# A change to a kernel

A Trainium2 kernel in raw Bass for eight cores. Each change is traced through the code before it is run; then its result is given, and at the end why.

## The inputs

From the reference program:

~~~python
kernel_name = 'mk_seq_postln_d1_jaxref_1024_2a9ca1'
def setup_inputs(seed: int = 0):
    np.random.seed(seed)
    _w = jnp.asarray
    def _L0_attn_setup():
        import jax, jax.numpy as jnp
        import numpy as np
        key = jax.random.key(seed)
        k_u, k_wl, k_b, k_c = jax.random.split(key, 4)
        B_, T, D, N = (4, 4096, 1024, 256)
        u = jax.random.normal(k_u, (B_, T, D), dtype=jnp.float32)
        Wl = jax.random.normal(k_wl, (N, D), dtype=jnp.float32) * 0.02
        bl = jnp.full((N,), 2.0, dtype=jnp.float32)
        xav_b = 0.5 * np.sqrt(6.0 / (D + N))
        Wb = jax.random.uniform(k_b, (N, D), dtype=jnp.float32, minval=-xav_b, maxval=xav_b)
        xav_c = 0.5 * np.sqrt(6.0 / (N + D))
        Wc = jax.random.uniform(k_c, (D, N), dtype=jnp.float32, minval=-xav_c, maxval=xav_c)
        Dp = jnp.zeros((D,), dtype=jnp.float32)
        return {'u': u, 'Wl': Wl, 'bl': bl, 'Wb': Wb, 'Wc': Wc, 'Dp': Dp}
    _L0_attn_in = _L0_attn_setup()
    def _L0_ffn_setup():
        import jax, jax.numpy as jnp
        import numpy as np
        DIM = 1024
        HIDDEN = 3072
        SCALE = 1.0 / 127.0
        def _dequant(w_int, dtype):
            return w_int.astype(dtype) * jnp.asarray(SCALE, dtype)
        key = jax.random.key(seed)
        k_x, k_g, k_u, k_d = jax.random.split(key, 4)
        x = jax.random.normal(k_x, (4, 2048, DIM), dtype=jnp.float32)
        w_gate = jax.random.randint(k_g, (HIDDEN, DIM), -127, 128, dtype=jnp.int32)
        w_up = jax.random.randint(k_u, (HIDDEN, DIM), -127, 128, dtype=jnp.int32)
        w_down = jax.random.randint(k_d, (DIM, HIDDEN), -127, 128, dtype=jnp.int32)
        return {'x': x, 'w_gate': w_gate, 'w_up': w_up, 'w_down': w_down}
    _L0_ffn_in = _L0_ffn_setup()
    _d = {
        "L0_attn_u": _L0_attn_in["u"],
        "L0_attn_Wl": _L0_attn_in["Wl"],
        "L0_attn_bl": _L0_attn_in["bl"],
        "L0_attn_Wb": _L0_attn_in["Wb"],
        "L0_attn_Wc": _L0_attn_in["Wc"],
        "L0_attn_Dp": _L0_attn_in["Dp"],
        "L0_ffn_w_gate": _L0_ffn_in["w_gate"],
        "L0_ffn_w_up": _L0_ffn_in["w_up"],
        "L0_ffn_w_down": _L0_ffn_in["w_down"],
    }
    _x0 = _d["L0_attn_u"]
    _d["L0_attn_u"] = jax.random.normal(jax.random.fold_in(jax.random.key(seed), 1), (4, 4096, 1024), dtype=_x0.dtype)
    del _x0
    return _d
~~~

## The kernel

This version passes the check below. Parts that the changes do not touch are left out, as marked.

~~~python
import contextlib
import numpy as np
import concourse.bass as bass
import concourse.mybir as mybir
from concourse.bass_utils import run_bass_kernel_spmd
F32 = mybir.dt.float32
BF16 = mybir.dt.bfloat16
F16 = mybir.dt.float16
I32 = mybir.dt.int32
AF = mybir.ActivationFunctionType
OP = mybir.AluOpType
P = 128
# ... lines 13 to 18 left out
SCALE = float(np.float32(1.0 / 127.0))
# ... lines 20 to 36 left out
def build_nc():
    nc = bass.Bass("TRN2", target_bir_lowering=False)
    def ext(name, shape, dt):
        return nc.dram_tensor(name, shape, dt, kind="ExternalInput").ap()
# ... lines 41 to 51 left out
    xh_s = nc.dram_tensor("xh_s", [4, P, 3584], F16).ap()
    xl_s = nc.dram_tensor("xl_s", [4, P, 3584], BF16).ap()
    base = (nc.sbuf_base + 63) // 64 * 64
    size = {F32: 4, BF16: 2, F16: 2, I32: 4}
    def at(name, off, cols, dt):
        return nc.alloc_sbuf_tensor_at(name, [P, cols], dt, offset=base + off).ap()
    X0, GU = 0, 57344
    H0 = GU + 28672
    WD = H0 + 43008
    AC = WD + 28672
    WK = AC + 36864
    SM = WK + 14336
    x_hi = at("x_hi", X0, 4 * 3584, F16)
    x_lo = at("x_lo", X0 + 28672, 4 * 3584, BF16)
    wg_o = [at(f"wg_o{k}", GU + 14336 * k, 3584, F16) for k in range(2)]
    wu_o = [at(f"wu_o{k}", GU + 14336 * k + 7168, 3584, F16) for k in range(2)]
    wd_o = [at(f"wd_o{k}", WD + 7168 * k, 3584, F16) for k in range(4)]
    h_hi = [at(f"h_hi{k}", H0 + 14336 * k, 3584, F16) for k in range(3)]
    h_lo = [at(f"h_lo{k}", H0 + 14336 * k + 7168, 3584, BF16) for k in range(3)]
    acc = [at(f"acc{k}", AC + 4096 * k, 1024, F32) for k in range(9)]
    sg = [at(f"sg{k}", WK + 2048 * k, 512, F32) for k in range(4)]
    su = [at(f"su{k}", WK + 8192 + 2048 * k, 512, F32) for k in range(3)]
    wlb_f = at("wlb_f", X0, 4096, F32)
# ... lines 75 to 106 stand in the diff
    stat2 = at("stat2", SM + 896, 96, F32)
    mv2 = at("mv2", SM + 1280, 16, F32)
    sd2 = at("sd2", SM + 1344, 8, F32)
    rs2 = at("rs2", SM + 1376, 8, F32)
    nm2 = at("nm2", SM + 1408, 8, F32)
    with contextlib.ExitStack() as ctx:
        E = ctx.enter_context
        pp = [E(nc.psum_tensor(f"pp{i}", [P, 1024], F32)) for i in range(4)]
        def bank(i):
            return pp[i // 2][:, (i % 2) * 512:(i % 2 + 1) * 512]
        def sem(name):
            return E(nc.semaphore(name))
        g_init = sem("g_init")
        ld_w = [sem(f"ld_w{k}") for k in range(8)]
        ld_u = [sem(f"ld_u{k}") for k in range(4)]
        ld_f = [sem(f"ld_f{k}") for k in range(8)]
        ld_wc, ld_dp, ld_bl = sem("ld_wc"), sem("ld_dp"), sem("ld_bl")
        ld_r = [sem(f"ld_r{k}") for k in range(4)]
        ld_rx = [sem(f"ld_rx{k}") for k in range(4)]
        st_x = [sem(f"st_x{k}") for k in range(4)]
        act_wh, dve_wl, act_wc, dve_wc, act_dp = (
            sem("act_wh"), sem("dve_wl"), sem("act_wc"), sem("dve_wc"), sem("act_dp"))
# ... lines 129 to 136 stand in the diff
        st_xh, st_xl = sem("st_xh"), sem("st_xl")
        ld_g = [sem(f"ld_g{k}") for k in range(2)]
        ld_up = [sem(f"ld_up{k}") for k in range(2)]
        ld_d = [sem(f"ld_d{k}") for k in range(4)]
        pool_s, pool_d = sem("pool_s"), sem("pool_d")
        pe_gu, pe_dn = sem("pe_gu"), sem("pe_dn")
        act_s, dve_c, act_g, dve_m = sem("act_s"), sem("dve_c"), sem("act_g"), sem("dve_m")
        act_h, dve_l, dve_e, dve_s = sem("act_h"), sem("dve_l"), sem("dve_e"), sem("dve_s")
        ld_a = [sem(f"ld_a{k}") for k in range(8)]
        ld_x = [sem(f"ld_x{k}") for k in range(7)]
        dve_st2, act_sd2, dve_nm2, act_o = (
            sem("dve_st2"), sem("act_sd2"), sem("dve_nm2"), sem("act_o"))
        st_o = [sem(f"st_o{k}") for k in range(9)]
        block = E(nc.Block())
        def xop(t, piece, op, lo):
# ... lines 152 to 163 stand in the diff
            return ap.rearrange("p (d n) -> p d n", d=2)
        def xmov(lo, op, dc):
            v = (x_lo if lo else x_hi).rearrange("p (t c o d n) -> p t c o d n", t=2, c=2, o=7, d=2)
# ... lines 167 to 172 left out
        def _(e):
            def proj_mm(g, c, dc, k):
                row = (0, 2, 1, 3)[c]
# ... lines 176 to 182 left out
            def proj(g, c):
# ... lines 184 to 192 left out
                ins.then_inc(pe_p, 1)
            def y_block(t, b, pair):
# ... lines 195 to 206 stand in the diff
                    e.wait_ge(dve_r, 4 * t + b - 1)
                for dh in range(2):
                    k = 0
                    for a in range(2):
                        s = slice(a * 512 + b * P, a * 512 + (b + 1) * P)
                        w = slice(a * D + dh * 512, a * D + dh * 512 + 512)
                        for (st, wt) in [(s_hi, wc_hi), (s_lo, wc_hi), (s_hi, wc_lo)]:
                            ins = e.matmul(bank(2 * pair + dh), st[:, s], wt[:, w],
                                           start=(k == 0), stop=(k == 5))
                            k += 1
                ins.then_inc(pe_y, 1)
            def tr(t, h, pair):
                if h == 0:
                    e.wait_ge(act_x, 4 * t + 4)
                elif t == 3:
                    e.wait_ge(act_b, 12 + h)
                elif h >= 2:
                    e.wait_ge(act_b, 4 * t + h - 1)
                d0 = (h % 2) * 4 + (h // 2) * 2
                for dl in range(2):
                    for b in range(4):
                        ins = e.transpose(pp[pair][:, dl * 512 + b * P:dl * 512 + (b + 1) * P],
                                          rows[t][b][:, (d0 + dl) * P:(d0 + dl + 1) * P], id32)
                ins.then_inc(pe_tr, 1)
            for dc in range(DC):
# ... lines 232 to 235 left out
                for c in range(4):
                    ins = proj_mm(0, c, dc, 3 * dc)
                    if dc == DC - 1:
                        ins.then_inc(pe_p, 1)
# ... lines 240 to 256 left out
            def down(g, i):
# ... lines 258 to 264 left out
                if g == 0 and i < 2:
                    e.wait_ge(act_b, 16)
# ... lines 267 to 297 left out
            for n in range(2 * NQ):
                dl = 0
                for s in range(14):
# ... lines 301 to 307 left out
                    if n == 0 and s == 0:
                        e.wait_ge(act_xh, 16)
                        e.wait_ge(dve_xl, 16)
# ... lines 311 to 325 left out
                        e.wait_ge(act_s, 6 * n + 1 + up)
                    if k == 3:
# ... lines 328 to 334 stand in the diff
                        e.wait_ge(act_s, 6 * n + 5 + up)
                    if k == 6:
# ... lines 337 to 339 left out
                    for dc in range(4):
                        w = slice(wi * 512 + dc * P, wi * 512 + (dc + 1) * P)
                        for lo in (False, True):
                            ins = e.matmul(two(bank(bk)), wt[:, w], xmov(lo, xi, dc),
                                           start=(i == 0 and k in (0, 1, 3)),
# ... lines 345 to 354 stand in the diff
                            di += 1
                    if n == 2 * NQ - 1:
# ... lines 357 to 370 left out
        def _(e):
# ... lines 372 to 376 left out
            def uh(g, k):
                e.wait_ge(ld_u[k], 16 * g)
                if g >= 2:
                    e.wait_ge(pe_p, 4 * (g - 1))
                e.copy(out=u_hi[g % 2][:, k * 1024:(k + 1) * 1024], in_=ut[k]).then_inc(act_uh, 1)
            def sig(g, a):
                e.wait_ge(pe_p, 4 * g + 2 * a + 1)
                if g:
                    e.wait_ge(dve_scan, 2 * (g - 1) + a + 1)
                e.activation(out=lam[a], in_=bank(2 * a), func=AF.Sigmoid,
                             bias=bl_sb[:, a:a + 1], scale=1.0).then_inc(act_sig, 1)
            def state_hi(t, a):
                e.wait_ge(dve_scan, 2 * (NT + t) + a + 1)
                if t:
# ... lines 391 to 404 stand in the diff
                if t:
                    e.wait_ge(dve_xl, 8 * (t - 1) + 4 * piece + 3)
                e.copy(out=(b2 if side else b1)[piece], in_=pp[pair][:, :]).then_inc(act_b, 1)
            def xh_b(t, piece):
                e.wait_ge(act_b, 4 * t + 2 * piece + 2)
# ... lines 410 to 418 stand in the diff
            def xh_t(t, piece):
                e.wait_ge(dve_t, 4 * (2 * t + piece + 1))
                e.copy(out=xt_ops(t, piece, False), in_=tt).then_inc(act_xh, 1)
# ... lines 422 to 427 left out
            for g in range(NT):
# ... lines 429 to 433 left out
                if g == 1:
# ... lines 435 to 437 left out
                    e.add(out=dp1, in_=dp1, add=1.0).then_inc(act_dp, 1)
                sig(g, 1)
            e.wait_ge(g_init, 3)
            for t in range(NT):
# ... lines 442 to 451 left out
                if t >= 2:
                    xh_b(t - 2, 0)
                sig(g, 0)
                if t >= 2:
                    xh_t(t - 2, 0)
                if more:
                    uh(g + 1, 2)
                if t >= 2:
                    xh_b(t - 2, 1)
# ... lines 461 to 467 stand in the diff
                sig(g, 1)
            state_hi(NT - 1, 1)
            for h in range(4):
                b_copy(2, h, 2 + h % 2)
            def chain_copy(n, k, bk, dst):
                e.wait_ge(pe_gu, 14 * n + (1, 2, 5, 6, 9, 10)[k])
                if n:
                    e.wait_ge(dve_l, made(n - 1) + ((3, 4, 7, 7, 5, 7) if n <= NS
                                                    else (1, 1, 4, 4, 2, 2))[k])
                e.copy(out=dst, in_=bank(bk)).then_inc(act_s, 1)
            def silu(n, k):
                if k == 2:
                    e.wait_ge(pe_gu, 14 * n + 11)
                    if n:
                        e.wait_ge(dve_l, made(n - 1) + (5 if n <= NS else 3))
                    src = bank(0)
                else:
                    e.wait_ge(dve_c, 6 * n + (1, 3, 0, 5)[k])
                    src = sg[(0, 2, 3, 1)[k]]
                e.activation(out=sg[(0, 2, 3, 1)[k]], in_=src, func=AF.Silu, bias=0.0,
                             scale=SCALE).then_inc(act_g, 1)
            def hid_hi(n, op):
                if n < NS:
                    if op in (0, 1, 5):
                        e.wait_ge(dve_m, 4 * n + {0: 1, 1: 2, 5: 4}[op])
                    else:
                        e.wait_ge(dve_s, 4 * n + {2: 1, 4: 2, 3: 3, 6: 4}[op])
                    src = (sg[0], sg[2], su[0], su[2], sg[3], sg[1], su[1])[op]
                else:
                    e.wait_ge(dve_m, 4 * n + {0: 1, 1: 2, 2: 3, 5: 4}[op])
                    src = {0: sg[0], 1: sg[2], 2: sg[3], 5: sg[1]}[op]
# ... lines 499 to 506 stand in the diff
                a = acc[acc_of(0, i)]
                e.activation(out=a, in_=a, func=AF.Identity, bias=nm2[:, i:i + 1],
                             scale=rs2[:, i:i + 1]).then_inc(act_o, 1)
            def sqrt2(h):
                e.wait_ge(dve_st2, 12 * (h + 1))
                e.activation(out=sd2[:, 4 * h:4 * h + 4],
# ... lines 513 to 530 stand in the diff
                if n in (NQ + 1, NQ + 2):
                    sqrt2(n - NQ - 1)
# ... lines 533 to 571 stand in the diff
                a = acc[acc_of(1, i)]
                e.wait_ge(dve_st2, 24 + 3 * (tb + 1))
                e.activation(out=sd2[:, i:i + 1], in_=mv2[:, 2 * i + 1:2 * i + 2],
                             func=AF.Sqrt, bias=eps_sb[:, 0:1], scale=1.0).then_inc(act_sd2, 1)
                e.wait_ge(dve_nm2, 4 + 2 * (tb + 1))
                e.activation(out=a, in_=a, func=AF.Identity, bias=nm2[:, i:i + 1],
                             scale=rs2[:, i:i + 1]).then_inc(act_o, 1)
        @block.vector
        def _(e):
            def ul_first(dc):
                k, j = divmod(dc, 2)
                e.wait_ge(act_uh, dc + 1)
                e.tensor_tensor(out=u_lo[0][:, dc * 512:(dc + 1) * 512],
                                in0=ut[k][:, j * 512:(j + 1) * 512],
                                in1=u_hi[0][:, dc * 512:(dc + 1) * 512],
                                op=OP.subtract).then_inc(dve_ul, 1)
            def ul(g, k):
                c = slice(k * 1024, (k + 1) * 1024)
                e.wait_ge(act_uh, 4 * g + 4 + k + 1)
                e.tensor_tensor(out=u_lo[g % 2][:, c], in0=ut[k], in1=u_hi[g % 2][:, c],
                                op=OP.subtract).then_inc(dve_ul, 1)
            def scan(g, a):
                i = 2 * g + a + 1
                e.wait_ge(act_sig, i)
                e.wait_ge(pe_p, 4 * g + 2 * a + 2)
# ... lines 597 to 601 left out
                e.tensor_tensor_scan(out=st_[a][g % 2], data0=lam[a], data1=bank(2 * a + 1),
                                     initial=st_[a][(g - 1) % 2][:, 511:512] if g else 0.0,
                                     op0=OP.mult, op1=OP.add).then_inc(dve_scan, 1)
            def state_lo(t, a):
                e.wait_ge(act_sh, 2 * t + a + 1)
# ... lines 607 to 632 stand in the diff
                e.wait_ge(act_b, 4 * t + 2 * piece + 2)
                if v:
                    e.wait_ge(act_xh, v)
                    e.wait_ge(dve_xl, v)
                t1, t2, t3, t4 = [two(tt[:, k * 512:(k + 1) * 512]) for k in range(4)]
                b11, b12 = halves(b1[piece], 0), halves(b1[piece], 1)
                b21, b22 = halves(b2[piece], 0), halves(b2[piece], 1)
                e.tensor_tensor(out=t1, in0=b12, in1=b11, op=OP.subtract).then_inc(dve_t, 1)
                e.tensor_tensor(out=t3, in0=b22, in1=b12, op=OP.subtract).then_inc(dve_t, 1)
                e.wait_ge(dve_t, v + 1)
                e.tensor_tensor(out=t2, in0=b22, in1=t1, op=OP.subtract).then_inc(dve_t, 1)
                e.wait_ge(dve_t, v + 3)
# ... lines 645 to 652 stand in the diff
                                    in1=two(xop(t, piece, k, False)),
                                    op=OP.subtract).then_inc(dve_xl, 1)
            def xl_t(t, piece):
                e.wait_ge(act_xh, 4 * (2 * t + piece + 1))
                e.tensor_tensor(out=xt_ops(t, piece, True), in0=tt, in1=xt_ops(t, piece, False),
                                op=OP.subtract).then_inc(dve_xl, 1)
            for dc in range(DC):
                e.wait_ge(act_wh, dc + 1)
                c = slice(dc * 512, (dc + 1) * 512)
                e.tensor_tensor(out=wlb_lo[:, c], in0=wlb_f[:, c], in1=wlb_hi[:, c],
                                op=OP.subtract).then_inc(dve_wl, 1)
                ul_first(dc)
            for g in range(NT):
# ... lines 666 to 670 left out
                if g == 1:
                    e.wait_ge(act_wc, 1)
                    e.tensor_tensor(out=wc_lo, in0=wc_f, in1=wc_hi,
                                    op=OP.subtract).then_inc(dve_wc, 1)
                scan(g, 1)
            for t in range(NT):
# ... lines 677 to 679 left out
                if t >= 2:
                    sums(t - 2, 0)
                more = g + 1 < 2 * NT
                if more:
                    ul(g + 1, 0)
                    ul(g + 1, 1)
# ... lines 686 to 703 stand in the diff
                    xl_t(t - 2, 1)
                scan(g, 1)
            state_lo(NT - 1, 1)
            def chain_add(n, k):
                dst = (sg[0], su[0], sg[2], su[2], sg[1], su[1])[k]
                e.wait_ge(pe_gu, 14 * n + (7, 8, 9, 10, 13, 14)[k])
                e.wait_ge(act_s, 6 * n + (1, 2, 5, 6, 3, 4)[k])
                e.tensor_tensor(out=dst, in0=dst, in1=bank((4, 5, 2, 3, 2, 3)[k]),
                                op=OP.add).then_inc(dve_c, 1)
            def mult(n, k):
                g = sg[(0, 2, 3, 1)[k]]
                e.wait_ge(act_g, 4 * n + k + 1)
                if k == 2:
                    e.wait_ge(pe_gu, 14 * n + 12)
                    src = bank(1)
                else:
                    e.wait_ge(dve_c, 6 * n + (2, 4, 0, 6)[k])
                    src = su[(0, 2, 0, 1)[k]]
                e.scalar_tensor_tensor(out=g, in0=src, scalar=HK, in1=g, op0=OP.mult,
                                       op1=OP.mult).then_inc(dve_m, 1)
            def s1(n):
                e.wait_ge(dve_m, 4 * n + 3)
                e.tensor_tensor(out=su[0], in0=sg[3], in1=sg[0], op=OP.add).then_inc(dve_s, 1)
            def s3(n):
                e.tensor_tensor(out=sg[3], in0=sg[2], in1=sg[3], op=OP.subtract).then_inc(dve_s, 1)
            def s2(n):
                e.wait_ge(dve_s, 4 * n + 1)
                e.tensor_tensor(out=su[2], in0=su[0], in1=sg[2], op=OP.subtract).then_inc(dve_s, 1)
            def s4(n):
                e.wait_ge(dve_m, 4 * n + 4)
                e.wait_ge(dve_s, 4 * n + 3)
                e.tensor_tensor(out=su[1], in0=sg[1], in1=su[2], op=OP.subtract).then_inc(dve_s, 1)
            def hid_lo(n, op):
                if n < NS:
                    src = (sg[0], sg[2], su[0], su[2], sg[3], sg[1], su[1])[op]
                    e.wait_ge(act_h, made(n) + op + 1)
                else:
                    src = {0: sg[0], 1: sg[2], 2: sg[3], 5: sg[1]}[op]
                    e.wait_ge(act_h, made(n) + {0: 1, 1: 2, 2: 3, 5: 4}[op])
# ... lines 743 to 749 stand in the diff
            def add_to(m, half, b, dh, bk):
                i = 2 * b + half
                a = acc[acc_of(m, i)][:, dh * 512:(dh + 1) * 512]
                e.scalar_tensor_tensor(out=a, in0=bank(bk), scalar=OF, in1=a,
                                       op0=OP.mult, op1=OP.add).then_inc(dve_e, 1)
# ... lines 755 to 783 left out
            def norm2(h):
# ... lines 785 to 788 left out
                e.scalar_tensor_tensor(
                    out=nm2[:, c], in0=mv2.rearrange("p (b v) -> p b v", v=2)[:, c, 0],
                    scalar=-1.0, in1=rs2[:, c], op0=OP.mult, op1=OP.mult).then_inc(dve_nm2, 1)
            di = 0
            for n in range(2 * NQ):
                dl = 0
                for s in range(14):
                    p = n - 1
                    if n and p < NS:
# ... lines 798 to 804 left out
                        if s == 2:
                            hid_lo(p, 6)
                    elif n:
                        if s == 0:
                            hid_lo(p, 2)
                            mult(p, 3)
                        if s == 1:
                            hid_lo(p, 5)
                    if s == 6:
# ... lines 814 to 826 stand in the diff
                        mult(n, 2)
                        if n < NS:
                            s1(n)
                            s3(n)
                    if s == 12:
# ... lines 832 to 834 left out
                        if n < NS:
                            hid_lo(n, 2)
                    if s == 13:
                        chain_add(n, 5)
                    if n == 0:
                        if s == 0:
# ... lines 841 to 871 stand in the diff
                            di += 1
# ... lines 873 to 894 left out
            def finish2(tb):
# ... lines 896 to 899 left out
                e.scalar_tensor_tensor(out=nm2[:, i:i + 1], in0=mv2[:, 2 * i:2 * i + 1],
                                       scalar=-1.0, in1=rs2[:, i:i + 1], op0=OP.mult,
                                       op1=OP.mult).then_inc(dve_nm2, 1)
# ... lines 903 to 910 left out
        def _(e):
            e.memset(id32, 0.0).then_inc(g_init, 1)
            e.memset(eps_sb, EPS).then_inc(g_init, 1)
# ... lines 914 to 926 stand in the diff
                    e.wait_ge(pe_gu, 14 * (n - 1))
# ... lines 928 to 933 left out
            def weight_sums(n):
# ... lines 935 to 939 left out
                for w in (wg_o, wu_o):
                    e.tensor_tensor(out=blk(w, 4), in0=blk(w, 2), in1=blk(w, 3),
                                    op=OP.add).then_inc(pool_s, 1)
                e.wait_ge(pool_s, v + 2)
                for w in (wg_o, wu_o):
                    e.tensor_tensor(out=blk(w, 5), in0=blk(w, 4), in1=blk(w, 0),
                                    op=OP.subtract).then_inc(pool_s, 1)
                for w in (wg_o, wu_o):
                    e.tensor_tensor(out=blk(w, 2), in0=blk(w, 0), in1=blk(w, 2),
                                    op=OP.subtract).then_inc(pool_s, 1)
                e.wait_ge(pool_s, v + 4)
                for w in (wg_o, wu_o):
                    e.tensor_tensor(out=blk(w, 6), in0=blk(w, 1), in1=blk(w, 5),
                                    op=OP.subtract).then_inc(pool_s, 1)
            def down_sums(n):
                w = [wd_o[n % 4][:, k * 512:(k + 1) * 512] for k in range(7)]
                e.wait_ge(ld_d[n % 4], 16 * (n // 4 + 1))
                e.tensor_tensor(out=w[4], in0=w[3], in1=w[2], op=OP.subtract).then_inc(pool_d, 1)
                e.wait_ge(pool_d, 4 * n + 1)
                e.tensor_tensor(out=w[3], in0=w[1], in1=w[3], op=OP.subtract).then_inc(pool_d, 1)
# ... lines 960 to 990 stand in the diff
                weight_sums(n)
# ... lines 992 to 995 left out
        def _(e):
            def load_u(g, k):
# ... lines 998 to 1006 stand in the diff
                e.wait_ge(act_x, 4 * t + b + 1)
                e.dma_start(out=x1_s[4 * t + b, :, :], in_=rows[t][b]).then_inc(st_x[b], 16)
# ... lines 1009 to 1017 stand in the diff
                e.dma_start(out=acc[acc_of(m, i)], in_=x1_s[8 * m + blk, :, :]).then_inc(ld_a[i], 16)
# ... lines 1019 to 1032 left out
            e.dma_start(out=dp1, in_=dp_h[:, :]).then_inc(ld_dp, 16)
            for g in range(2, NT + 1):
                for k in range(4):
                    load_u(g, k)
                if g in (2, 3):
                    for b in range(4):
                        load_rows(g - 2, b)
            for t in range(1, NT):
# ... lines 1041 to 1043 left out
                if t == 3:
                    for b in range(4):
                        load_rows(2, b)
                if t >= 2:
# ... lines 1048 to 1066 stand in the diff
            store_ops(3, 1)
            for i in (5, 6, 7):
                load_acc(0, i)
            load_acc(1, 0)
            e.wait_ge(st_xh, 64)
            e.wait_ge(st_xl, 64)
            for k, (_, xi) in enumerate(ORDER):
                e.wait_ge(pe_gu, 14 * (NQ - 1) + 2 * k + 2)
                for xt, src in ((x_hi, xh_s), (x_lo, xl_s)):
                    e.dma_start(
                        out=xt.rearrange("p (c o n) -> p c o n", c=4, o=7)[:, :, xi, :],
# ... lines 1078 to 1135 left out
~~~

## The check

Each version is built for the chip and then run in the instruction-level simulator with its race detector on. The run must end, and the outputs must be finite and agree with the reference within bounds. A version can fail by a data race, a semaphore race, a deadlock, NaN or inf, wrong values, a read of memory that it has not written, or a refusal by the build. The simulator fills memory that was never written with NaN and refuses most reads of bytes that still belong to an earlier tile.

## Change 1, to the kernel above

~~~diff
--- before.py
+++ after.py
@@ -75,32 +75,33 @@
     wc_f = at("wc_f", X0 + 16384, 2048, F32)
     ut = [at(f"ut{k}", GU + 4096 * k, 1024, F32) for k in range(4)]
     wlb_hi = at("wlb_hi", GU + 16384, 4096, BF16)
-    u_hi = [at(f"u_hi{k}", GU + 24576 + 16384 * k, 4096, BF16) for k in range(2)]
-    u_lo = [at(f"u_lo{k}", GU + 32768 + 16384 * k, 4096, BF16) for k in range(2)]
-    sx_hi = at("sx_hi", H0 + 28672, 3584, F16)
-    sx_lo = at("sx_lo", H0 + 35840, 3584, BF16)
+    u_hi = [at(f"u_hi{k}", GU + (40960, 32768)[k], 4096, BF16) for k in range(2)]
+    u_lo = [at(f"u_lo{k}", GU + (49152, 24576)[k], 4096, BF16) for k in range(2)]
+    sx_hi = [at(f"sx_hi{k}", (H0 + 28672, WD + 14336)[k], 3584, F16) for k in range(2)]
+    sx_lo = [at(f"sx_lo{k}", (H0 + 35840, WD + 21504)[k], 3584, BF16) for k in range(2)]
     wlb_lo = at("wlb_lo", WD, 4096, BF16)
     dp1 = at("dp1", WD + 8192, 1024, F32)
-    s_hi = at("s_hi", WD + 12288, 1024, BF16)
-    s_lo = at("s_lo", WD + 14336, 1024, BF16)
-    rows_w = [at(f"rows{k}", WD + 16384 + 4096 * k, 1024, F32) for k in range(3)]
-    rows_w.append(at("rows3", AC + 8192, 1024, F32))
+    rows_w = [at(f"rows{k}", WD + 12288 + 4096 * k, 1024, F32) for k in range(4)]
+    rows_u = [at(f"rowu{k}", GU + 40960 + 4096 * k, 1024, F32) for k in range(4)]
     rows_x = [at(f"rowx{k}", X0 + 43008 + 4096 * k, 1024, F32) for k in range(3)]
     rows_x.append(at("rowx3", X0 + 24576, 1024, F32))
-    rows = [rows_w, rows_x, rows_w, rows_w]
+    rows = [rows_w, rows_x, rows_w, rows_u]
     wc_hi = at("wc_hi", AC, 2048, BF16)
     wc_lo = at("wc_lo", AC + 4096, 2048, BF16)
+    s_hi = at("s_hi", AC + 8192, 1024, BF16)
+    s_lo = at("s_lo", AC + 10240, 1024, BF16)
     b1 = [at(f"b1_{k}", AC + 12288 + 8192 * k, 1024, F32) for k in range(2)]
     b2 = [at(f"b2_{k}", AC + 16384 + 8192 * k, 1024, F32) for k in range(2)]
     tt = at("tt", AC + 28672, 2048, F32)
     lam = [at("lam0", WK, 512, F32), at("lam1", WK + 10240, 512, F32)]
     st_ = [[at("st0_0", WK + 2048, 512, F32), at("st0_1", WK + 6144, 512, F32)],
            [at("st1_0", WK + 8192, 512, F32), at("st1_1", WK + 12288, 512, F32)]]
+    junk = at("junk", WK + 4096, 1024, BF16)
     id32 = at("id32", SM, 128, F32)
     bl_sb = at("bl_sb", SM + 512, 2, F32)
     eps_sb = at("eps_sb", SM + 544, 1, F32)
-    stat = at("stat", SM + 576, 48, F32)
-    mv = at("mv", SM + 768, 8, F32)
+    rsum = at("rsum", SM + 576, 4, F32)
+    vsum = at("vsum", SM + 608, 4, F32)
     sd = at("sd", SM + 800, 4, F32)
     rs = at("rs", SM + 832, 4, F32)
     nm = at("nm", SM + 864, 4, F32)
@@ -129,8 +130,8 @@
         act_uh, dve_ul = sem("act_uh"), sem("dve_ul")
         pe_p, act_sig, dve_scan = sem("pe_p"), sem("act_sig"), sem("dve_scan")
         act_sh, dve_sl = sem("act_sh"), sem("dve_sl")
-        pe_y, pool_ud, dve_r, dve_st, dve_nm = (
-            sem("pe_y"), sem("pool_ud"), sem("dve_r"), sem("dve_st"), sem("dve_nm"))
+        pe_y, dve_ud, dve_r, act_v, dve_nm = (
+            sem("pe_y"), sem("dve_ud"), sem("dve_r"), sem("act_v"), sem("dve_nm"))
         act_sd, act_x = sem("act_sd"), sem("act_x")
         pe_tr, act_b, dve_t, act_xh, dve_xl = (
             sem("pe_tr"), sem("act_b"), sem("dve_t"), sem("act_xh"), sem("dve_xl"))
@@ -152,12 +153,12 @@
             if t < 2:
                 c = ((t * 2 + piece) * 7 + op) * 512
                 return (x_lo if lo else x_hi)[:, c:c + 512]
-            return (sx_lo if lo else sx_hi)[:, op * 512:(op + 1) * 512]
+            return (sx_lo if lo else sx_hi)[piece][:, op * 512:(op + 1) * 512]
         def xt_ops(t, piece, lo):
             if t < 2:
                 c = ((t * 2 + piece) * 7 + 3) * 512
                 return (x_lo if lo else x_hi)[:, c:c + 2048]
-            return (sx_lo if lo else sx_hi)[:, 1536:3584]
+            return (sx_lo if lo else sx_hi)[piece][:, 1536:3584]
         def halves(bt, h):
             return bt.rearrange("p (d h n) -> p d h n", d=2, h=2)[:, :, h, :]
         def two(ap):
@@ -195,12 +196,7 @@
                 if b == 0:
                     e.wait_ge(act_sh, 2 * t + 2)
                     e.wait_ge(dve_sl, 2 * t + 2)
-                if t == 3:
-                    if b == 0:
-                        e.wait_ge(act_b, 12)
-                    else:
-                        e.wait_ge(dve_r, 12 + b)
-                elif b < 2:
+                if b < 2:
                     if t:
                         e.wait_ge(act_b, 4 * (t - 1) + 3 + b)
                 else:
@@ -328,7 +324,7 @@
                         if n:
                             e.wait_ge(dve_c, 6 * (n - 1) + 1 + up)
                         else:
-                            e.wait_ge(act_b, 11)
+                            e.wait_ge(dve_r, 15)
                     if k == 4:
                         e.wait_ge(act_s, 6 * n + 3 + up)
                     if k == 5:
@@ -345,10 +341,10 @@
                                            stop=(i == 7 and k in (3, 5, 6)), skip_group_check=True)
                             i += 1
                     ins.then_inc(pe_gu, 1)
-                    if n == 0 and s in (5, 7, 9, 11):
-                        y_block(3, (s - 5) // 2, 3)
-                    if n == 1 and s in (4, 5, 6, 7):
-                        tr(3, s - 4, 3)
+                    if n == 0 and s in (1, 2, 3, 4):
+                        y_block(3, s - 1, 2 + (s - 1) % 2)
+                    if n == 0 and s in (10, 11, 12, 13):
+                        tr(3, s - 10, 3)
                     if n >= 2:
                         for _ in range(DN[n % 2][s]):
                             down(di // 28, di % 28)
@@ -391,14 +387,20 @@
                     e.wait_ge(pe_y, 4 * t)
                 e.copy(out=s_hi[:, a * 512:(a + 1) * 512],
                        in_=st_[a][t % 2]).then_inc(act_sh, 1)
-            def norm1(t):
-                e.wait_ge(dve_st, 3 * (4 * t + 4))
-                e.activation(out=sd, in_=mv.rearrange("p (b v) -> p b v", v=2)[:, :, 1], func=AF.Sqrt,
-                             bias=eps_sb[:, 0:1], scale=1.0).then_inc(act_sd, 1)
+            def var(t, b):
+                e.wait_ge(dve_r, 4 * t + b + 1)
+                if 4 * t + b:
+                    e.wait_ge(act_v, 4 * t + b)
+                e.activation(out=junk, in_=rows[t][b], func=AF.Square, bias=rsum[:, b:b + 1],
+                             scale=-1024.0, accum_out=vsum[:, b:b + 1]).then_inc(act_v, 1)
+            def sqrt1(t):
+                e.wait_ge(act_v, 4 * t + 4)
+                e.activation(out=sd, in_=vsum, func=AF.Sqrt, bias=eps_sb[:, 0:1],
+                             scale=2.0 ** -30).then_inc(act_sd, 1)
+            def norm1(t, b):
                 e.wait_ge(dve_nm, 2 * (t + 1))
-                for b in range(4):
-                    e.activation(out=rows[t][b], in_=rows[t][b], func=AF.Identity,
-                                 bias=nm[:, b:b + 1], scale=rs[:, b:b + 1]).then_inc(act_x, 1)
+                e.activation(out=rows[t][b], in_=rows[t][b], func=AF.Identity,
+                             bias=nm[:, b:b + 1], scale=rs[:, b:b + 1]).then_inc(act_x, 1)
             def b_copy(t, h, pair):
                 piece, side = divmod(h, 2)
                 e.wait_ge(pe_tr, 4 * t + h + 1)
@@ -410,9 +412,12 @@
                 if t == 1 and piece == 0:
                     for b in range(4):
                         e.wait_ge(st_x[b], 32)
-                if t >= 2 and 2 * t + piece > 4:
-                    e.wait_ge(st_xh, 16 * (2 * t + piece - 4))
-                    e.wait_ge(dve_xl, 4 * (2 * t + piece))
+                if t == 2 and piece:
+                    for b in range(4):
+                        e.wait_ge(st_x[b], 48)
+                if t == 3:
+                    e.wait_ge(st_xh, 16 * (piece + 1))
+                    e.wait_ge(dve_xl, 4 * (5 + piece))
                 e.copy(out=two(xop(t, piece, 0, False)), in_=halves(b1[piece], 0)).then_inc(act_xh, 1)
                 e.copy(out=two(xop(t, piece, 1, False)), in_=halves(b2[piece], 0)).then_inc(act_xh, 1)
                 e.copy(out=two(xop(t, piece, 2, False)), in_=halves(b2[piece], 1)).then_inc(act_xh, 1)
@@ -461,7 +466,11 @@
                 if more:
                     uh(g + 1, 3)
                 if t:
-                    norm1(t - 1)
+                    for b in range(4):
+                        var(t - 1, b)
+                    sqrt1(t - 1)
+                    for b in range(4):
+                        norm1(t - 1, b)
                 if t >= 2:
                     xh_t(t - 2, 1)
                 state_hi(t, 0)
@@ -499,8 +508,12 @@
                 if n >= 3:
                     e.wait_ge(pe_dn, tiles_of(n - 3))
                 elif n == 2:
-                    e.wait_ge(st_xh, 64)
-                    e.wait_ge(st_xl, 64)
+                    e.wait_ge(st_xh, 48)
+                    e.wait_ge(st_xl, 48)
+                elif n == 1:
+                    e.wait_ge(pe_tr, 16)
+                    for b in range(4):
+                        e.wait_ge(st_x[b], 64)
                 c = slice(op * 512, (op + 1) * 512)
                 e.copy(out=h_hi[n % 3][:, c], in_=src).then_inc(act_h, 1)
             def norm2(i):
@@ -513,18 +526,23 @@
                              in_=mv2.rearrange("p (b v) -> p b v", v=2)[:, 4 * h:4 * h + 4, 1],
                              func=AF.Sqrt, bias=eps_sb[:, 0:1], scale=1.0).then_inc(act_sd2, 1)
             for n in range(2 * NQ):
+                if n == 0:
+                    xh_b(2, 0)
                 if n:
                     hid_hi(n - 1, 5)
                 chain_copy(n, 0, 0, sg[0])
-                if n == 0:
-                    xh_b(2, 0)
                 chain_copy(n, 1, 1, su[0])
                 if n and n - 1 < NS:
                     hid_hi(n - 1, 6)
                 if n == 0:
                     xh_t(2, 0)
+                    xh_b(2, 1)
+                    var(3, 0)
+                    var(3, 1)
+                    xh_t(2, 1)
                 if n == 1:
-                    norm1(3)
+                    xh_b(3, 0)
+                    xh_t(3, 0)
                 if n == 2:
                     xh_b(3, 1)
                     xh_t(3, 1)
@@ -533,39 +551,48 @@
                     e.wait_ge(dve_nm2, 2 * (n - NQ))
                     norm2(4 * (n - NQ - 1))
                     norm2(4 * (n - NQ - 1) + 1)
+                if n == 0:
+                    var(3, 2)
                 chain_copy(n, 2, 0, sg[1])
-                if n == 1:
-                    b_copy(3, 0, 3)
+                if n == 0:
+                    var(3, 3)
                 chain_copy(n, 3, 1, su[1])
-                if n == 1:
-                    b_copy(3, 1, 3)
                 if n == 0:
-                    xh_b(2, 1)
+                    sqrt1(3)
+                    norm1(3, 0)
+                    norm1(3, 1)
                 if n in (NQ + 1, NQ + 2):
                     norm2(4 * (n - NQ - 1) + 2)
                     norm2(4 * (n - NQ - 1) + 3)
-                if n == 1:
-                    b_copy(3, 2, 3)
-                silu(n, 0)
-                if n == 1:
-                    b_copy(3, 3, 3)
+                if n:
+                    silu(n, 0)
                 chain_copy(n, 4, 0, sg[2])
+                if n:
+                    hid_hi(n, 0)
+                else:
+                    norm1(3, 2)
+                    norm1(3, 3)
+                chain_copy(n, 5, 1, su[2])
                 if n == 0:
-                    xh_t(2, 1)
-                if n == 1:
-                    xh_b(3, 0)
-                hid_hi(n, 0)
-                chain_copy(n, 5, 1, su[2])
+                    silu(n, 0)
                 silu(n, 1)
-                if n == 1:
-                    xh_t(3, 0)
+                if n == 0:
+                    hid_hi(n, 0)
                 silu(n, 2)
                 hid_hi(n, 1)
+                if n == 0:
+                    b_copy(3, 0, 3)
                 hid_hi(n, 2)
+                if n == 0:
+                    b_copy(3, 1, 3)
                 if n < NS:
                     hid_hi(n, 3)
                     hid_hi(n, 4)
+                if n == 0:
+                    b_copy(3, 2, 3)
                 silu(n, 3)
+                if n == 0:
+                    b_copy(3, 3, 3)
             hid_hi(2 * NQ - 1, 5)
             for tb in range(8):
                 i = 2 * (tb % 4) + tb // 4
@@ -607,26 +634,26 @@
                 c = slice(a * 512, (a + 1) * 512)
                 e.tensor_tensor(out=s_lo[:, c], in0=st_[a][t % 2], in1=s_hi[:, c],
                                 op=OP.subtract).then_inc(dve_sl, 1)
+            def ud(t, b):
+                e.wait_ge(act_dp, 1)
+                if t == 1:
+                    e.wait_ge(ld_rx[b], 16)
+                else:
+                    e.wait_ge(ld_r[b], 16 * max(1, t))
+                e.tensor_tensor(out=rows[t][b], in0=rows[t][b], in1=dp1,
+                                op=OP.mult).then_inc(dve_ud, 1)
             def row(t, b):
                 i = 4 * t + b
-                e.wait_ge(pool_ud, i + 1)
+                e.wait_ge(dve_ud, i + 1)
                 e.wait_ge(pe_y, i + 1)
-                e.tensor_tensor(out=rows[t][b], in0=rows[t][b],
-                                in1=pp[3 if t == 3 else 2 + b % 2][:, :],
-                                op=OP.add).then_inc(dve_r, 1)
-                e.wait_ge(dve_r, i + 1)
-                for h in range(2):
-                    e.bn_stats(out=stat[:, b * 12 + h * 6:b * 12 + h * 6 + 6],
-                               in_=rows[t][b][:, h * 512:(h + 1) * 512]).then_inc(dve_st, 1)
-                e.wait_ge(dve_st, 3 * i + 2)
-                e.bn_aggr(out=mv[:, 2 * b:2 * b + 2],
-                          in_=stat[:, b * 12:b * 12 + 12]).then_inc(dve_st, 1)
+                e.scalar_tensor_tensor(out=rows[t][b], in0=rows[t][b], scalar=1.0,
+                                       in1=pp[2 + b % 2][:, :], op0=OP.mult, op1=OP.add,
+                                       accum_out=rsum[:, b:b + 1]).then_inc(dve_r, 1)
             def norm1(t):
                 e.wait_ge(act_sd, t + 1)
                 e.reciprocal(out=rs, in_=sd).then_inc(dve_nm, 1)
                 e.wait_ge(dve_nm, 2 * t + 1)
-                e.scalar_tensor_tensor(out=nm, in0=mv.rearrange("p (b v) -> p b v", v=2)[:, :, 0],
-                                       scalar=-1.0, in1=rs, op0=OP.mult,
+                e.scalar_tensor_tensor(out=nm, in0=rsum, scalar=-1.0 / 1024.0, in1=rs, op0=OP.mult,
                                        op1=OP.mult).then_inc(dve_nm, 1)
             def sums(t, piece):
                 v = 4 * (2 * t + piece)
@@ -645,8 +672,8 @@
                 e.tensor_tensor(out=t4, in0=b21, in1=t2, op=OP.subtract).then_inc(dve_t, 1)
             def xl_b(t, piece):
                 v = 4 * (2 * t + piece)
-                if t >= 2 and 2 * t + piece > 4:
-                    e.wait_ge(st_xl, 16 * (2 * t + piece - 4))
+                if t == 3:
+                    e.wait_ge(st_xl, 16 * (piece + 1))
                 for k, (bt, h) in enumerate([(b1, 0), (b2, 0), (b2, 1)]):
                     e.wait_ge(act_xh, v + k + 1)
                     e.tensor_tensor(out=two(xop(t, piece, k, True)), in0=halves(bt[piece], h),
@@ -686,18 +713,26 @@
                 if t >= 2:
                     xl_b(t - 2, 0)
                 if t:
-                    for b in range(4):
-                        row(t - 1, b)
+                    row(t - 1, 0)
+                    row(t - 1, 1)
                 if t >= 2:
                     xl_t(t - 2, 0)
+                if t:
+                    row(t - 1, 2)
+                    row(t - 1, 3)
+                if t >= 2:
+                    sums(t - 2, 1)
                 if t:
                     norm1(t - 1)
                 if more:
                     ul(g + 1, 2)
                     ul(g + 1, 3)
                 if t >= 2:
-                    sums(t - 2, 1)
                     xl_b(t - 2, 1)
+                if t != 1:
+                    for k in {0: (0, 1), 2: (2,), 3: (3,)}[t]:
+                        for b in range(4):
+                            ud(k, b)
                 scan(g, 0)
                 state_lo(t, 0)
                 if t >= 2:
@@ -743,7 +778,10 @@
                 if n >= 3:
                     e.wait_ge(pe_dn, tiles_of(n - 3))
                 elif n == 2:
-                    e.wait_ge(st_xl, 64)
+                    e.wait_ge(st_xl, 48)
+                elif n == 0 and op == 5:
+                    e.wait_ge(pe_tr, 16)
+                    e.wait_ge(st_x[0], 64)
                 c = slice(op * 512, (op + 1) * 512)
                 e.tensor_tensor(out=h_lo[n % 3][:, c], in0=src, in1=h_hi[n % 3][:, c],
                                 op=OP.subtract).then_inc(dve_l, 1)
@@ -814,13 +852,21 @@
                         chain_add(n, 0)
                     if s == 7:
                         chain_add(n, 1)
-                        mult(n, 0)
+                        if n == 0:
+                            norm1(3)
+                        else:
+                            mult(n, 0)
                     if s == 8:
                         chain_add(n, 2)
-                        hid_lo(n, 0)
+                        if n:
+                            hid_lo(n, 0)
                     if s == 9:
                         chain_add(n, 3)
+                        if n == 0:
+                            mult(n, 0)
                         mult(n, 1)
+                        if n == 0:
+                            hid_lo(n, 0)
                     if s == 10:
                         hid_lo(n, 1)
                     if s == 11:
@@ -841,31 +887,24 @@
                             sums(2, 0)
                             xl_b(2, 0)
                         if s == 1:
+                            row(3, 0)
                             xl_t(2, 0)
                         if s == 2:
+                            row(3, 1)
                             sums(2, 1)
-                        if s == 6:
+                        if s == 3:
                             xl_b(2, 1)
-                        if s == 8:
+                            row(3, 2)
+                        if s == 4:
                             xl_t(2, 1)
-                        if s in (6, 8, 10, 12):
-                            row(3, (s - 6) // 2)
-                    if n == 1:
+                            row(3, 3)
+                    if n in (1, 2):
                         if s == 1:
-                            norm1(3)
-                        if s == 8:
-                            sums(3, 0)
-                        if s == 9:
-                            xl_b(3, 0)
-                        if s == 10:
-                            xl_t(3, 0)
-                        if s == 12:
-                            sums(3, 1)
-                    if n == 2:
-                        if s == 1:
-                            xl_b(3, 1)
+                            sums(3, n - 1)
                         if s == 2:
-                            xl_t(3, 1)
+                            xl_b(3, n - 1)
+                        if s == 4:
+                            xl_t(3, n - 1)
                     if n >= 2:
                         for _ in range(DN[n % 2][s]):
                             add_down(di // 28, di % 28)
@@ -914,13 +953,6 @@
             e.wait_ge(g_init, 2)
             e.affine_select(out=id32, in_=id32, compare_op=OP.not_equal, fill=1.0, base=0,
                             pattern=[[-1, P]], channel_multiplier=1).then_inc(g_init, 1)
-            def ud(t, b):
-                if t == 1:
-                    e.wait_ge(ld_rx[b], 16)
-                else:
-                    e.wait_ge(ld_r[b], 16 * max(1, t))
-                e.tensor_tensor(out=rows[t][b], in0=rows[t][b], in1=dp1,
-                                op=OP.mult).then_inc(pool_ud, 1)
             def load_gu(n):
                 q = n % NQ
                 if n >= 2:
@@ -960,31 +992,24 @@
                 e.tensor_tensor(out=w[5], in0=w[1], in1=w[4], op=OP.subtract).then_inc(pool_d, 1)
                 e.wait_ge(pool_d, 4 * n + 3)
                 e.tensor_tensor(out=w[6], in0=w[0], in1=w[5], op=OP.subtract).then_inc(pool_d, 1)
-            e.wait_ge(act_dp, 1)
-            for t in (0, 1):
-                for b in range(4):
-                    ud(t, b)
             e.wait_ge(act_uh, 8 + 4 * (2 * NT - 1))
             e.wait_ge(dve_ul, 8 + 4 * (2 * NT - 1))
             load_gu(0)
-            for b in range(4):
-                ud(2, b)
             weight_sums(0)
             e.wait_ge(pe_p, 8 * NT)
             load_gu(1)
             load_d(0)
-            for b in range(4):
-                ud(3, b)
             weight_sums(1)
             down_sums(0)
             load_gu(2)
-            e.wait_ge(pe_y, 16)
+            e.wait_ge(dve_ud, 16)
+            e.wait_ge(pe_tr, 12)
+            e.wait_ge(st_x[0], 48)
             load_d(1)
             weight_sums(2)
             down_sums(1)
-            e.wait_ge(pe_tr, 16)
-            for b in range(4):
-                e.wait_ge(st_x[b], 64)
+            e.wait_ge(st_xh, 64)
+            e.wait_ge(st_xl, 64)
             for n in range(3, 2 * NQ):
                 load_gu(n)
                 load_d(n - 1)
@@ -998,9 +1023,12 @@
                 e.wait_ge(dve_ul, 2 * k + 2 if g == 1 else 4 * (g - 1) + 4 + k + 1)
                 e.dma_start(out=ut[k], in_=u_t[g, k, :, :]).then_inc(ld_u[k], 16)
             def load_rows(t, b):
-                if t >= 2:
-                    e.wait_ge(pe_tr, 4 * (t - 1 if t == 2 else t))
-                    e.wait_ge(st_x[b], 16 if t == 2 else 48)
+                if t == 2:
+                    e.wait_ge(pe_tr, 4)
+                    e.wait_ge(st_x[b], 16)
+                if t == 3:
+                    e.wait_ge(pe_p, 28)
+                    e.wait_ge(dve_ud, 12)
                 e.dma_start(out=rows[t][b], in_=u_r[4 * t + b, :, :]
                             ).then_inc((ld_rx if t == 1 else ld_r)[b], 16)
             def store_x1(t, b):
@@ -1009,9 +1037,9 @@
             def store_ops(t, piece):
                 k = 2 * (t - 2) + piece
                 e.wait_ge(act_xh, 4 * (2 * t + piece + 1))
-                e.dma_start(out=xh_s[k, :, :], in_=sx_hi).then_inc(st_xh, 16)
+                e.dma_start(out=xh_s[k, :, :], in_=sx_hi[piece]).then_inc(st_xh, 16)
                 e.wait_ge(dve_xl, 4 * (2 * t + piece + 1))
-                e.dma_start(out=xl_s[k, :, :], in_=sx_lo).then_inc(st_xl, 16)
+                e.dma_start(out=xl_s[k, :, :], in_=sx_lo[piece]).then_inc(st_xl, 16)
             def load_acc(m, i):
                 blk = dram_block(i)
                 e.wait_ge(st_x[blk % 4], 16 * (2 * m + blk // 4 + 1))
@@ -1048,19 +1076,16 @@
                     for b in range(4):
                         store_x1(t - 2, b)
             for b in range(4):
+                load_rows(3, b)
+            for b in range(4):
                 store_x1(2, b)
-            for b in range(4):
-                load_rows(3, b)
             store_ops(2, 0)
             store_ops(2, 1)
             for b in range(4):
                 store_x1(3, b)
             e.wait_ge(pe_y, 16)
-            load_acc(0, 0)
-            load_acc(0, 1)
-            e.wait_ge(pe_tr, 16)
-            e.wait_ge(st_x[3], 64)
-            load_acc(0, 2)
+            for i in (0, 1, 2):
+                load_acc(0, i)
             store_ops(3, 0)
             load_acc(0, 3)
             load_acc(0, 4)
~~~

### Trace

1. The hunks in order.
- Layout: `u_hi`, `u_lo`, `sx_hi[2]`, `sx_lo[2]`, `s_hi`, `s_lo`, `rows_w`, new `rows_u`, `junk`, `rsum`, `vsum`.
- Semaphores: `pool_ud`/`dve_st` go, `dve_ud`/`act_v` come.
- `xop`/`xt_ops`: index `sx` by piece for t >= 2.
- PE: `y_block(3)` moves to n=0 s=1..4 on pairs 2 and 3; `tr(3)` to n=0 s=10..13; one bank wait becomes `dve_r` 15.
- ACT: `var`, `sqrt1`, split `norm1`; `xh_b` waits; `hid_hi` waits for n=1 and 2; new order in n=0 and n=1.
- DVE: `ud`, fused `row`, new `norm1`, `xl_b` wait, new orders, `hid_lo` waits.
- Pool: `ud` removed, load waits changed.
- SP: `load_rows` waits, `store_ops` per piece, row loads before x1 stores.

2. Layout in bytes: GU=57344, H0=86016, WD=129024, AC=157696, WK=194560. `u_lo1` is 81920..90112, `u_hi1` ..98304, `u_hi0` ..106496, `u_lo0` ..114688. `sx[0]` is 114688..129024, the bytes of `h_hi[2]`/`h_lo[2]`. `sx[1]` is 143360..157696, inside `rows_w` (141312..157696). `rows_u` is 98304..114688, exactly the index-0 u operands. `s_hi`/`s_lo` end at AC+12288, where `b1_0` begins. `junk` is WK+4096..6144, between `st0_0` and `st0_1`, later `sg[2]`. The total does not grow.

3. Does `rows_u` overwrite live u operands? `load_rows(3)` has `e.wait_ge(pe_p, 28)`, so groups 0..6 are multiplied; group 7 uses index 1. Closed. Later overlaps: `h_lo[0]` covers 93184..100352, so op 5 starts at 98304, and `hid_lo(0,5)` waits `pe_tr` 16 and `st_x[0]` 64. `h_hi[1]` starts at 100352 and `hid_hi` for n=1 waits `pe_tr` 16 and all four `st_x` at 64. Closed.

4. Does `sx[1]` overwrite rows of t=2? `xh_b(2,1)` waits `act_b` 12, hence all transposes of t=2, and `st_x[b]` 48. `xl_b(2,1)` waits `act_xh` 21. `load_d(1)` and `down_sums(1)` touch WD+7168..14336: the tail of `wlb_lo`, behind Pool's wait for `pe_p` 32, and `dp1` and the head of row 0, covered by `dve_ud` 16, `pe_tr` 12 and `st_x[0]` 48. `load_d(2)` follows `st_xh` 64 and `st_xl` 64. Closed.

5. Statistics: `row` gives rsum = 1024*mean. Square(rsum - 1024x) sums to 2^30 * variance, and `scale=2.0 ** -30` undoes it; nm = -mean*rs. The DVE operand in PSUM is only one tensor, `in1`. Can `row(t,0)` overwrite `rsum` while ACT reads it? DVE `norm1(t-1)` has waited `act_sd`, which follows `act_v` 4t. `junk` against `sg[2]`: `sqrt1(3)` waits `act_v` 16 ahead of `chain_copy(0,4)`. Closed.

6. Is there a cycle in n=0? `y_block(3,2)` waits `dve_r` 13 and `y_block(3,3)` 14; DVE runs `row(3,0)` before `xl_t(2,0)` and `row(3,1)` after it. `xh_t(2,0)` needs only `pe_gu` 2 before it on ACT, reached at s=1. The bank-4 wait `dve_r` 15 comes after s=4. `tr(3,0)` at s=10 waits `act_x` 16; `norm1(3,3)` follows `chain_copy(0,4)` (`pe_gu` 9), and DVE `norm1(3)` follows `chain_add(0,1)` (`pe_gu` 8). At s=11, `tr(3,1)` waits `act_b` 13, behind `silu(0,2)` (`pe_gu` 11). `b_copy(3,1)` comes after `hid_hi(0,2)`, which needs `mult(0,2)` at `pe_gu` 12, signalled before that transpose. `tr(3,2)` needs `act_b` 14, `tr(3,3)` needs 15; `silu(0,3)` needs `pe_gu` 13, already signalled. No cycle.

7. The moved `ud`: ud(2) is in DVE iteration t=2 and needs `load_rows(2)`, which waits `pe_tr` 4 and `st_x` 16. ud(3) at t=3 needs `pe_p` 28 and `dve_ud` 12, both from earlier. DVE `row(t-1,2)` now stands behind `xl_t(t-2,0)`; the last two y blocks wait only for rows 0 and 1. Some PE and SP lines of this loop are left out; the printed waits show no cycle.

8. Store counts. The kernel before kept one `sx` pair, and `xh_b` for store k waited `st_xh` 16*k. So each store had completed before the next could be produced, and a partial count named one set of DMAs. Now (2,1) writes `sx[1]`, and its `xh_b` waits only `st_x[b]` 48, not `st_xh`.

SP issues `dma_start(out=xh_s[k, :, :], in_=sx_hi[piece]).then_inc(st_xh, 16)` for k=0 after `act_xh` 20, and for k=1 after `act_xh` 24. Does anything between hold k=1 until k=0 completes? SP waits `dve_xl` 20 then `act_xh` 24. ACT reaches 24 through `xh_t(2,1)`, which needs `dve_t` 24 only; DVE `sums(2,1)` needs `act_b`, `act_xh` and `dve_xl`. None needs `st_xh`. Both stores may be in flight.

9. The reader is `xh_b(3,0)`: `e.wait_ge(st_xh, 16 * (piece + 1))` = 16, followed by a copy into `sx_hi[0]`. That must mean k=0 has been read. Both DMAs add 16 to this semaphore, so 16 can come from k=1, or from a mixture of engine increments of both. Does queue order on SP close it? The Trainium skill's DMA page says that completion is not FIFO per issuing engine, and that two DMAs in flight on one semaphore can fill each other's count; it asks for one semaphore per in-flight slot. Queue order does not close it.

The time gap (ACT waits in n=1) makes it unlikely in practice, yet no dependency forces it.

10. `xl_b(3,0)` has a like wait, `e.wait_ge(st_xl, 16 * (piece + 1))`, but DVE reaches it behind `hid_lo(0,5)`'s wait for `st_x[0]` 64, a store that SP issues after both low stores and whose increments land after theirs. The fault of step 9 repeats at n=2: `hid_hi` waits `st_xh` 48 for k=2's read of `sx[0]`, while k=3 can already be issued, since `xh_b(3,1)` waits only 32. `hid_hi` waits `st_xl` 48 likewise. Waits at 64 count all four stores and are sound.

11. Other shared counts: `st_x[b]` for t=2 and t=3 stays separated, because ACT waits 48 in `xh_b(2,1)` before `norm1(3)` makes the next rows. `ld_r[b]` for t=3 is loaded after `dve_ud` 12, hence after the t=2 wait. These close; only `st_xh` and `st_xl` lost their serialization.

12. Weighing: layout, arithmetic, banks and progress hold where printed. The fault met first is the wait for `st_xh` at 16 with two unordered DMA increments behind it; a data race on `sx_hi[0]` is its consequence. The forecast is a semaphore race. The remaining doubt is whether the detector treats stores of one queue as ordered.

Verdict before the run: it fails with a semaphore race (chance of passing: 21 in 100).

### Result

The version failed with a semaphore race.

~~~text
SemaphoreRace: Activation (I-6884) waits for semaphore $160 st_xh >= 16, which can be met by SP (I-11702) (incremented it to 16) and also by SP (I-11706) (incremented it to 32): on hardware the wait may pass after either.
~~~

## Trying a fix

Steps 8 to 10 found it: Activation's `st_xh` >= 16 is the wait in `xh_b(3,0)`; SP's increments to 16 and 32 are stores k=0 and k=1. A repair must complete earlier stores before issuing the next, on `st_xl` too; `store_ops` covers every partial count.

~~~diff
--- before.py
+++ after.py
@@ -1037,4 +1037,7 @@
             def store_ops(t, piece):
                 k = 2 * (t - 2) + piece
+                if k:
+                    e.wait_ge(st_xh, 16 * k)
+                    e.wait_ge(st_xl, 16 * k)
                 e.wait_ge(act_xh, 4 * (2 * t + piece + 1))
                 e.dma_start(out=xh_s[k, :, :], in_=sx_hi[piece]).then_inc(st_xh, 16)
~~~

Each increment beyond a partial count is now ordered after the increments that the count covers, so waits at 16, 32 and 48 name definite stores. The new SP waits depend only on stores already issued, so they add no cycle. Both `sx` pairs remain, and all totals stay 64. The risk is a second fault that this one hid, perhaps in the reordered rows or left-out lines; the printed waits suggest none. Chance of passing: 83 in 100.

The patched version passed the check.

The run confirms that the added waits close the race and bring no deadlock; the patched version was not run on a chip. They cure the fault with more order than needed: operand stores of different pieces never overlap, and a high store waits for the earlier low one. "A repair must complete earlier stores before issuing the next" is false: one semaphore per store, with every wait on `st_xh` and `st_xl` changed to match, would also do.

## Why change 1 failed

The message shows one wait that the increments of two stores can meet, and the deciding rule is in the Trainium skill's DMA page: completion is not FIFO per issuing engine, and two DMAs in flight on one semaphore can fill each other's count. Before the change the reuse wait of the one `sx` pair protected these lines. On a chip the wait could pass while store (2,0) still reads `sx_hi[0]`, and stored operands could be corrupted; this was not run on a chip.

The trace in hindsight. Step 8 decided it, and step 9 applied the skill's rule to the wait at 16. The counts recomputed from the printed code hold: `act_xh` 20 and 24, `dve_xl` 20, `st_x[b]` 48, the layout bytes. The result settles the doubt left in step 12: the detector does not treat the increments of these two stores on `st_xh` as ordered by their queue. Step 10's further waits, `st_xl` 16 and `st_xh`/`st_xl` 48, were not reported. The patched version leaves all these waits as they are. It makes SP wait for both kinds of every earlier operand store, so a later increment is ordered after those that the wait counted, which is safe. Step 7 rested partly on left-out loop lines; the patched version leaves those orders unchanged and ends without deadlock.

To carry over. When a single staging buffer becomes two, check whether the old buffer-reuse wait was also what kept its DMAs one at a time on a shared semaphore; if so, give each in-flight slot its own semaphore, as the Trainium skill's DMA page asks, or make the issuing engine wait for the earlier DMA before it issues the next, or issue the next only after the wait on the partial count has passed.
